# A change to a kernel

A Trainium2 kernel in raw Bass. Each change is traced through the code before it is run; then its result is given, and at the end why.

## The inputs

The reference program's inputs, by name, type and shape:

~~~text
x: float32 [16, 256, 256]
ctx_1024: float32 [16, 256, 256]
mask_BxSxS2_bf0: bool [16, 256, 256]
mask_SxS_ik1: int32 [256, 256]
L0_xattn_Wq: float32 [256, 1024]
L0_xattn_bq: float32 [1024]
L0_xattn_Wk: float32 [256, 1024]
L0_xattn_bk: float32 [1024]
L0_xattn_Wv: float32 [256, 1024]
L0_xattn_bv: float32 [1024]
L0_xattn_Wo: float32 [1024, 256]
L0_xattn_bo: float32 [256]
L0_xattn_gamma: float32 [256]
L0_xattn_beta: float32 [256]
L1_xattn_q_w: float32 [256, 256]
L1_xattn_q_b: float32 [256]
L1_xattn_k_w: float32 [256, 256]
L1_xattn_k_b: float32 [256]
L1_xattn_v_w: float32 [256, 256]
L1_xattn_v_b: float32 [256]
L1_xattn_o_w: float32 [256, 256]
L1_xattn_o_b: float32 [256]
L1_xattn_cq_w: float32 [256, 256]
L1_xattn_cq_b: float32 [256]
L1_xattn_ck_w: float32 [256, 256]
L1_xattn_ck_b: float32 [256]
L1_xattn_cv_w: float32 [256, 256]
L1_xattn_cv_b: float32 [256]
L1_xattn_co_w: float32 [256, 256]
L1_xattn_co_b: float32 [256]
L1_xattn_lin1_w: float32 [256, 1024]
L1_xattn_lin1_b: float32 [1024]
L1_xattn_lin2_w: float32 [1024, 256]
L1_xattn_lin2_b: float32 [256]
L1_xattn_ln1_g: float32 [256]
L1_xattn_ln1_b: float32 [256]
L1_xattn_ln2_g: float32 [256]
L1_xattn_ln2_b: float32 [256]
L1_xattn_ln3_g: float32 [256]
L1_xattn_ln3_b: float32 [256]
~~~

## The kernel

This version passes the check below. Parts that the changes do not touch are left out, as marked.

~~~python
from contextlib import ExitStack
import numpy as np
import concourse.bass as bass
from concourse import mybir
# ... lines 5 to 10 stand in the diff
P = 128
BATCH, TOK, D = 16, 256, 256
TT, DT = TOK // P, D // P
HEADS = 16
PAIRS, QUADS = HEADS // 2, HEADS // 4
DH0, DH1 = 64, D // HEADS
INNER = HEADS * DH0
FF = 1024
SLOT = 32
# ... lines 20 to 55 stand in the diff
        for g in range(n + LAG_T + 1):
            if g < n:
                if order[g] == ("C", 0):
# ... lines 59 to 65 stand in the diff
                    pending += tail_b[t[1]]
            waiting = []
            if pending:
                steps.append(pending.pop(0))
            if 0 <= g - LAG_R < n:
                steps.append(("R",) + order[g - LAG_R])
            if 0 <= g - LAG_T < n:
                name, p = order[g - LAG_T]
# ... lines 74 to 84 left out
class Body:
    def __init__(self, a, b, before=None):
        self.a, self.b, self.before = a, b, before
        self.steps = schedule(a is not None, b is not None)
        self.pairs = [s[1:] for s in self.steps if s[0] == "S"]
    def batch(self, name):
        return self.a if name in STREAM_A else self.b
    def slot(self, name, p, ring):
        return self.pairs.index((name, p)) % ring
    def earlier(self, step, back, same):
        mine = [s for s in self.steps if same(s)]
        i = mine.index(step) - back
        if i >= 0:
            return mine[i], self.batch(mine[i][1])
        if self.before is None:
            return None
        last = [s for s in schedule(True, False) if same(s)][i]
        assert last[1] in STREAM_A and last == [s for s in schedule(True, True) if same(s)][i]
        return last, self.before
def program(nc, io):
    with ExitStack() as ctx:
        def sb(name, shape, dt=F32):
            return ctx.enter_context(nc.sbuf_tensor(name, shape, dt))
        def sem(name):
            return ctx.enter_context(nc.semaphore(name))
        wq0, wk0, wv0 = (sb(n, [P, DT, INNER]) for n in ("wq0", "wk0", "wv0"))
        wo0 = sb("wo0", [P, INNER // P, D])
        w1 = {n: sb("w_" + n, [P, DT, D]) for n in ("q", "k", "v", "cq", "ck", "cv")}
        w1o = {n: sb("w_" + n, [P, QUADS, D]) for n in ("o", "co")}
# ... lines 114 to 125 stand in the diff
        mask_u8 = sb("mask_u8", [P, TT, TOK], U8)
# ... lines 127 to 144 stand in the diff
        xb_t = sb("xb_t", [P, DT, TOK])
        stats = {s: sb("stats_" + s, [P, TT, 6]) for s in "ab"}
# ... lines 147 to 152 stand in the diff
        ps_av = bank("ps_av")
        ps_gd = [bank("ps_gd0"), bank("ps_gd1")]
        ps_ga = bank("ps_ga")
        two = lambda t: t[:, :].rearrange("p (a n) -> p a n", a=2)
        w_in = {n: sem("w_in_" + n) for n in ("proj0", "out0", "attn1", "mlp", "small", "mask")}
        x_in, m_in = sem("x_in"), sem("m_in")
        out_done = sem("out_done")
        const_ready = sem("const_ready")
        dve_const = sem("dve_const")
        mask_read = sem("mask_read")
# ... lines 163 to 169 stand in the diff
        recipd = {s: sem("recipd_" + s) for s in att}
        normed = {s: sem("normed_" + s) for s in att}
        turned = {s: sem("turned_" + s) for s in att}
        pt_act = {s: sem("pt_act_" + s) for s in att}
        pt_dve = {s: sem("pt_dve_" + s) for s in att}
        weighed = {s: sem("weighed_" + s) for s in att}
# ... lines 176 to 182 stand in the diff
        res_ready = {n: sem("res_" + n) for n in ("x", "ln0", "ln1", "ln2")}
        tok_view = lambda t: t.rearrange("b (t p) d -> p b t d", p=P)
        x_d, c_d, m_d, o_d = (tok_view(io[n]) for n in
                              ("x", "ctx_1024", "mask_BxSxS2_bf0", "out"))
        wide = lambda n: io[n].rearrange("(k p) n -> p k n", p=P)
        column = lambda n: io[n].rearrange("(k p) -> p k", p=P)
        L0, L1 = "L0_xattn_", "L1_xattn_"
        def count(b, per, n):
            return b * per + n
        def jobs_of(name):
            return DVE_JOBS.get(name) or ACT_JOBS[name]
        ring = {**{n: (lambda s: s[0] == "J" and s[1] in DVE_JOBS) for n in DVE_JOBS},
                **{n: (lambda s: s[0] == "J" and s[1] in ACT_JOBS) for n in ACT_JOBS}}
        def bank_of(body, step):
            if step[1] in ACT_JOBS:
                return ps_ga
            mine = [s for s in body.steps if ring[step[1]](s)]
# ... lines 200 to 232 stand in the diff
            sp.dma_start(wo0[:, :, :], wide(L0 + "Wo")).then_inc(w_in["out0"], 16)
            for n in w1:
                sp.dma_start(w1[n][:, :, :], wide(f"{L1}{n}_w")).then_inc(w_in["attn1"], 16)
            sp.wait_ge(const_ready, 1)
            for n in w1o:
                src = io[f"{L1}{n}_w"].rearrange("(q j d) n -> j d q n", j=4, d=DH1)
                for j in range(4):
# ... lines 240 to 251 stand in the diff
            def wait_bank_free(body, step):
                last = body.earlier(step, 2 if step[1] in DVE_JOBS else 1, ring[step[1]])
                if last:
                    (_, name, i), b = last
                    pe.wait_ge(taken[name], count(b, jobs_of(name), i + 1))
            def product(out, lhs, rhs):
                n = len(lhs)
                for i in range(n):
# ... lines 260 to 279 left out
            def job(body, step):
                _, name, i = step
                b = body.batch(name)
                first = body.before is None
                ps = two(bank_of(body, step))
                wait_bank_free(body, step)
                if name == "xT":
                    pe.wait_ge(x_in, count(b, 32, 32))
# ... lines 288 to 290 left out
                elif name in ("q", "k"):
                    pe.wait_ge(taken["xT" if name == "q" else "cT"], count(b, 1, 1))
                    if first:
                        pe.wait_ge(w_in["proj0"], 48)
                    last = columns_out(ps, wq0 if name == "q" else wk0, 2 * i, x_t if name == "q" else c_t)
                elif name == "v":
                    pe.wait_ge(taken["cT"], count(b, 1, 1))
                    t, half = i // 2, i % 2
                    last = product(bank_of(body, step)[:, :], [c_t[:, d, t * P:(t + 1) * P] for d in range(DT)],
                                   [wv0[:, d, half * 512:half * 512 + 512] for d in range(DT)])
                elif name == "kc":
                    if first:
                        pe.wait_ge(w_in["attn1"], 16 * 14)
                    last = columns_out(ps, w1["ck"], 0, c_t)
                elif name == "vc":
                    if first:
                        pe.wait_ge(w_in["attn1"], 16 * 14)
                    last = tokens_out(ps, c_t, w1["cv"])
                elif name == "wo":
                    pe.wait_ge(ctx_out["A"], count(b, QUADS, QUADS))
                    if first:
# ... lines 312 to 321 stand in the diff
                    last = columns_out(ps, w1[{"qs": "q", "ks": "k", "qc": "cq"}[name]], 0, xb_t)
                elif name == "vs":
                    last = tokens_out(ps, xb_t, w1["v"])
                elif name in ("os", "oc"):
                    s = "B" if name == "os" else "C"
                    pe.wait_ge(ctx_out[s], count(b, QUADS, QUADS))
                    last = tokens_out(ps, ctx1, w1o["o" if name == "os" else "co"])
                elif name == "h":
                    pe.wait_ge(taken["x3T"], count(b, 1, 1))
                    if i == 0:
                        pe.wait_ge(w_in["mlp"], 32)
                    last = columns_out(ps, wl1, 2 * i, xb_t)
                elif name == "y":
                    pe.wait_ge(taken["h"], count(b, 4, 4))
                    last = tokens_out(ps, h_t, wl2)
                last.then_inc(filled[name], 1)
            def scores(body, step):
                _, s, p = step
                b = body.batch(s)
                if s == "A":
# ... lines 342 to 361 stand in the diff
                _, s, p = step
                b = body.batch(s)
                src = prob[:, body.slot(s, p, P_RING)]
                pe.wait_ge(normed[s], count(b, PAIRS, p + 1))
                last_pair = body.earlier(step, 1, lambda x: x[0] == "T")
                for e in range(2):
                    if last_pair:
                        (_, s0, p0), b0 = last_pair
                        pe.wait_ge((pt_act, pt_dve)[e][s0], count(b0, PAIRS, p0 + 1))
                    for kt in range(TT):
                        for qt in range(TT):
                            last = nc.tensor.transpose(two(ps_t[e])[:, kt, qt * P:(qt + 1) * P],
                                                       src[:, e, qt, kt * P:(kt + 1) * P], ident[:, :])
                    last.then_inc(turned[s], 1)
            def weigh(body, step):
                _, s, quad = step
                b = body.batch(s)
                pe.wait_ge(pt_act[s], count(b, PAIRS, 2 * quad + 2))
                pe.wait_ge(pt_dve[s], count(b, PAIRS, 2 * quad + 2))
# ... lines 381 to 387 stand in the diff
                    pe.wait_ge(ctx_out[s0], count(b0, QUADS, q0 + 1))
                if s == "A":
                    for j in range(2):
                        pt = prob_t[:, body.slot(s, 2 * quad + j, PT_RING)]
                        for kt in range(TT):
                            for e in range(2):
                                h = 4 * quad + 2 * j + e
                                last = nc.tensor.matmul(two(ps_av)[e * DH0:(e + 1) * DH0, j, :],
                                                        v0[:, kt, h * DH0:(h + 1) * DH0], pt[:, e, kt, :],
                                                        start=kt == 0, stop=kt == TT - 1)
# ... lines 398 to 406 stand in the diff
            pe.wait_ge(const_ready, 2)
            for body in bodies(pe):
                for step in body.steps:
                    {"J": job, "S": scores, "T": turn, "AV": weigh}.get(step[0], lambda *_: None)(body, step)
        @block.scalar
# ... lines 412 to 426 stand in the diff
                b = body.batch(name)
                if name not in ACT_JOBS:
# ... lines 429 to 440 stand in the diff
                                                ACT.Relu if name == "h" else ACT.Identity,
                                                bias=bias[:, c:c + 1])
                last.then_inc(taken[name], 1)
            def exps(body, step):
                _, s, p = step
                b = body.batch(s)
                slot = body.slot(s, p, P_RING)
                for e in range(2):
                    act.wait_ge(masked[s], count(b, HEADS, 2 * p + e + 1))
                    for t in range(TT):
                        tile = prob[:, slot, e, t, :]
                        last = nc.scalar.activation(tile, tile, ACT.Exp, bias=ext[:, slot, e, t:t + 1],
                                                    scale=-1.0, accum_out=sums[:, slot, e, t:t + 1])
                last.then_inc(exped[s], 1)
            def evac_turned(body, step):
                _, s, p = step
                act.wait_ge(turned[s], count(body.batch(s), HEADS, 2 * p + 1))
                nc.scalar.activation(prob_t[:, body.slot(s, p, PT_RING), 0], two(ps_t[0]),
                                     ACT.Copy).then_inc(pt_act[s], 1)
            def evac_weighed(body, step):
# ... lines 461 to 470 stand in the diff
                        step[0], lambda *_: None)(body, step)
        @block.vector
# ... lines 473 to 489 stand in the diff
                return value if isinstance(value, int) else dve.to_reg(value)
            def job(body, step):
                _, name, i = step
                b = body.batch(name)
                if name == "cT":
                    dve.wait_ge(m_in, count(b, 16, 16))
                    nc.vector.tensor_scalar(mask_a[:, :, :], mask_u8[:, :, :], 0.0, -BIG,
                                            ALU.not_equal, ALU.mult).then_inc(mask_read, 1)
                if name not in DVE_JOBS:
                    return
                bank = bank_of(body, step)
                ps = two(bank)
                dve.wait_ge(filled[name], count(b, jobs_of(name), i + 1))
# ... lines 503 to 547 stand in the diff
                last.then_inc(ln_dve[ln], 1)
            def layer_norm(body, step):
# ... lines 550 to 569 stand in the diff
                slot = body.slot(s, p, P_RING)
                if s == "A" and p == 0:
# ... lines 572 to 578 stand in the diff
                                "C": zero[:, :].to_broadcast([P, TOK])}[s]
                        last = nc.vector.tensor_tensor_reduce(
                            out=prob[:, slot, e, t, :], in0=two(ps_s[e])[:, t, :], in1=mask,
                            scale=-SCALE[s], scalar=BIG, op0=ALU.add, op1=ALU.min,
                            accum_out=ext[:, slot, e, t:t + 1])
                    last.then_inc(masked[s], 1)
            def reciprocals(body, step):
                _, s, p = step
                slot = body.slot(s, p, P_RING)
                dve.wait_ge(exped[s], count(body.batch(s), PAIRS, p + 1))
                nc.vector.reciprocal(recip[:, slot], sums[:, slot]).then_inc(recipd[s], 1)
            def evac_turned(body, step):
                _, s, p = step
                dve.wait_ge(turned[s], count(body.batch(s), HEADS, 2 * p + 2))
                nc.vector.tensor_copy(prob_t[:, body.slot(s, p, PT_RING), 1], two(ps_t[1])).then_inc(pt_dve[s], 1)
# ... lines 594 to 597 left out
        @block.gpsimd
        def _(pool):
            nc.gpsimd.memset(w1o["o"][:, :, :], 0.0).then_inc(pool_step, 1)
            pool.wait_ge(pool_step, 1)
            nc.gpsimd.memset(w1o["co"][:, :, :], 0.0).then_inc(const_ready, 1)
            pool.wait_ge(const_ready, 1)
            nc.gpsimd.memset(ident[:, :], 1.0).then_inc(pool_step, 1)
# ... lines 605 to 619 stand in the diff
                _, name, i = step
                b = body.batch(name)
                if name == "xT":
                    pool.wait_ge(x_in, count(b, 32, 32))
# ... lines 624 to 633 stand in the diff
                    nc.gpsimd.tensor_tensor(rstd[k][:, :], var_eps[k][:, :], minus_half[:, :],
# ... lines 635 to 648 stand in the diff
                pool.wait_ge(recipd[s], count(body.batch(s), PAIRS, p + 1))
                flat = prob[:, slot].rearrange("p e t k -> p (e t) k")
                nc.gpsimd.tensor_tensor(flat, flat,
                                        recip[:, slot].rearrange("p e t -> p (e t)").unsqueeze(2)
                                        .to_broadcast([P, 2 * TT, TOK]), ALU.mult).then_inc(normed[s], 1)
            for body in bodies(pool):
                for step in body.steps:
                    {"J": job, "LN": next_residual, "R": normalize}.get(
                        step[0], lambda *_: None)(body, step)
_OUT = (BATCH, TOK, D)
def kernel(**inputs):
# ... lines 660 to 663 left out
    io = {n: nc.dram_tensor(n, a.shape, mybir.dt.from_np(a.dtype), kind="ExternalInput").ap()
          for n, a in arrays.items()}
    io["out"] = nc.dram_tensor("out", _OUT, F32, kind="ExternalOutput").ap()
    program(nc, io)
    return run_bass_kernel_spmd(nc, [arrays], core_ids=[0]).results[0]["out"]
~~~

## The check

Each version is built for the chip and then run in the instruction-level simulator with its race detector on. The run must end, and the outputs must be finite and agree with the reference within bounds. A version can fail by a data race, a semaphore race, a deadlock, NaN or inf, wrong values, a read of memory that it has not written, or a refusal by the build. The simulator fills memory that was never written with NaN and refuses most reads of bytes that still belong to an earlier tile. The race detector takes semaphore waits and drains, with what follows from them, as order. Queue order serves between TensorE's matmuls and transposes, except in the row-tile case below; on another engine it does not order a compute instruction's write after an earlier compute instruction's read, whatever the distance. It also counts as data races, when nothing orders them, two engines on one PSUM bank and 32-partition quadrant, reads included; two matmuls from different row tiles of one tiling mode into one bank and quadrant; and two Pool instructions in which different Q7 cores both read or both write the same 16 partitions, the cores being counted from each operand's start partition. A wait on an engine's compute instruction covers its earlier compute instructions. Most reads of SBUF or PSUM bytes last written under another tensor's name are refused, padding included.

## Change 1, to the kernel above

~~~diff
--- before.py
+++ after.py
@@ -5,6 +5,7 @@
 ALU = mybir.AluOpType
 ACT = mybir.ActivationFunctionType
 F32 = mybir.dt.float32
+F32R = mybir.dt.float32r
 BF16 = mybir.dt.bfloat16
 I32 = mybir.dt.int32
 U8 = mybir.dt.uint8
@@ -20,36 +21,38 @@
 EPS = 1e-5
 BIG = 2.0 ** 127
 SCALE = {"A": DH0 ** -0.5, "B": DH1 ** -0.5, "C": DH1 ** -0.5}
-P_RING, PT_RING = 4, 3
+P_RING, PT_RING = 3, 3
 LAG_R, LAG_T = 1, 2
-DVE_JOBS = {"q": 4, "v": 4, "vc": 1, "wo": 1, "qs": 1, "vs": 1, "os": 1, "qc": 1, "oc": 1, "y": 1}
-ACT_JOBS = {"xT": 1, "cT": 1, "k": 4, "kc": 1, "x1T": 1, "ks": 1, "x2T": 1, "x3T": 1, "h": 4}
-STREAM_A = {"A", "q", "v", "vc", "wo", "xT", "cT", "k", "kc", "ln0"}
+DVE_JOBS = {"q": 4, "v": 4, "kc": 1, "wo": 1, "qs": 1, "ks": 1, "os": 1, "qc": 1, "oc": 1, "y": 1}
+ACT_JOBS = {"xT": 1, "cT": 1, "k": 4, "vc": 1, "x1T": 1, "vs": 1, "x2T": 1, "x3T": 1, "h": 4}
+STREAM_A = {"A", "q", "v", "vc", "wo", "xT", "cT", "k", "kc", "ln0", "load"}
+LN_STEPS = {"ln0": 3, "ln1": 3, "ln2": 3, "ln3": 5}
+Q0_RING = 2
 def schedule(a, b):
     job = lambda name, i=0: ("J", name, i)
-    qkv = [job(n, i) for i in range(4) for n in ("q", "k", "v")]
     pre, order, after = [], [], {}
-    def put(key, *steps):
-        after.setdefault(key, []).extend(steps)
-    if a:
-        pre += [job("xT"), job("cT")] + (qkv[:4] if b else qkv)
-    if b:
-        pre += [job("x1T"), job("qs"), job("ks"), job("vs")]
     quad = lambda n, i: [(n, 2 * i), (n, 2 * i + 1)]
     if a and b:
+        pre = [job("xT"), job("cT"), ("IO", "load", 0), job("q", 0), job("x1T"), job("k", 0),
+               job("qs"), job("ks"), ("DMA", "B", 0), job("vs"), job("q", 1), job("k", 1),
+               job("v", 0), job("v", 1), job("v", 2)]
         order = sum((quad("B", i) for i in range(4)), [])
-        order += quad("A", 0) + quad("A", 1)
-        order += quad("C", 0) + quad("C", 1) + quad("A", 2) + quad("C", 2) + quad("C", 3) + quad("A", 3)
-        for i, step in enumerate(qkv[4:]):
-            put(("S", "B", i), step)
+        order += quad("A", 0) + quad("A", 1) + sum((quad("C", i) for i in range(4)), [])
+        order += quad("A", 2) + quad("A", 3)
+        after = {("B", 1): [job("v", 3)], ("B", 3): [job("k", 2)], ("B", 5): [job("k", 3)],
+                 ("A", 1): [job("q", 2)], ("A", 3): [job("q", 3)]}
     elif a:
+        pre = [job("xT"), job("cT"), ("IO", "load", 0), job("q", 0), job("k", 0), job("q", 1),
+               job("k", 1)] + [job("v", i) for i in range(4)] + [job("k", 2), job("k", 3)]
         order = sum((quad("A", i) for i in range(4)), [])
+        after = {("A", 1): [job("q", 2)], ("A", 3): [job("q", 3)]}
     else:
-        order = sum((quad("B", i) for i in range(4)), []) + sum((quad("C", i) for i in range(4)), [])
+        pre = [job("x1T"), job("qs"), job("ks"), ("DMA", "B", 0), job("vs")]
+        order = sum((quad(n, i) for n in "BC" for i in range(4)), [])
     steps = list(pre)
-    tail_b = {"B": [job("os"), ("LN", "ln1", 0), job("x2T"), job("qc")],
+    tail_b = {"B": [job("os"), ("LN", "ln1", 0), job("x2T"), job("qc"), ("DMA", "C", 0)],
               "C": [job("oc"), ("LN", "ln2", 0), job("x3T"), job("h", 0), job("h", 1), job("h", 2),
-                    job("h", 3), job("y"), ("LN", "ln3", 0)]}
+                    job("h", 3), job("y"), ("LN", "ln3", 0), ("IO", "store", 0)]}
     def attend(order):
         n = len(order)
         waiting, pending = [], []
@@ -59,7 +62,7 @@
                     steps.extend(pending)
                     pending = []
                 steps.append(("S",) + order[g])
-                steps.extend(after.get(("S",) + order[g], []))
+                steps.extend(after.get(order[g], []))
             for t in waiting:
                 steps.append(t)
                 if t[2] == QUADS - 1 and t[1] in tail_b:
@@ -114,12 +117,11 @@
         wl1 = sb("wl1", [P, DT, FF])
         wl2 = sb("wl2", [P, FF // P, D])
         col = {n: sb("col_" + n, [P, k]) for n, k in
-               (("bq0", 8), ("bk0", 8), ("q", DT), ("k", DT), ("cq", DT), ("ck", DT), ("l1", FF // P))}
+               (("bq0", 8), ("bk0", 8), ("bv0", 8), ("q", DT), ("k", DT), ("cq", DT), ("ck", DT),
+                ("l1", FF // P), ("g0", DT), ("b0", DT), ("g1", DT), ("b1", DT), ("g2", DT), ("b2", DT))}
         row = {n: sb("row_" + n, [P, k]) for n, k in
-               (("bv0", INNER), ("bo0", D), ("v", D), ("o", D), ("cv", D), ("co", D), ("l2", D),
-                ("g0", D), ("b0", D), ("g1", D), ("b1", D), ("g2", D), ("b2", D), ("g3", D), ("b3", D))}
+               (("bo0", D), ("v", D), ("cv", D), ("g0", D), ("b0", D), ("g1", D), ("b1", D), ("g2", D), ("b2", D), ("g3", D), ("b3", D))}
         ident = sb("ident", [P, P])
-        head_rows = sb("head_rows", [P, P // DH1])
         zero = sb("zero", [P, 1])
         minus_half, eps = sb("minus_half", [P, TT]), sb("eps", [P, TT])
         x_tok, c_tok = sb("x_tok", [P, TT, D]), sb("c_tok", [P, TT, D])
@@ -127,18 +129,20 @@
         mask_a = sb("mask_a", [P, TT, TOK], BF16)
         mask_b = sb("mask_b", [P, TT, TOK], BF16)
         x_t, c_t = sb("x_t", [P, DT, TOK]), sb("c_t", [P, DT, TOK])
-        qz0 = sb("qz0", [P, HEADS, TOK])
+        qz0 = sb("qz0", [P, Q0_RING * HEADS // 4, TOK])
         k0_ctx = sb("k0_ctx", [P, PAIRS, TOK])
         v0 = sb("v0", [P, TT, INNER])
         prob = sb("prob", [P, P_RING, 2, TT, TOK])
         prob_t = sb("prob_t", [P, PT_RING, 2, TT, TOK])
         ext, sums, recip = (sb(n, [P, P_RING, 2, TT]) for n in ("ext", "sums", "recip"))
-        q1 = sb("q1", [P, DT, TOK])
-        qz1 = sb("qz1", [P, HEADS, TOK])
-        h_t = qz1[:, 0:FF // P, :]
-        k_t = {"B": sb("k_self", [P, DT, TOK]), "C": sb("k_cross", [P, DT, TOK])}
-        v_pad = {"B": sb("v_self", [P, TT, HEADS, SLOT]), "C": sb("v_cross", [P, TT, HEADS, SLOT])}
+        qk = sb("qk", [P, DT, TOK])
+        k_hl = {"B": sb("k_self_hl", [P, 2, DT, TOK]), "C": sb("k_cross_hl", [P, 2, DT, TOK])}
+        k4 = sb("k4", [P, PAIRS, TOK], F32R)
+        q4 = sb("q4", [P, HEADS, TOK], F32R)
+        h_t = sb("h_t", [P, FF // P, TOK])
+        v1 = {"B": sb("v_self", [P, TT, D + DH1]), "C": sb("v_cross", [P, TT, D + DH1])}
         ctx1 = sb("ctx1", [P, QUADS, TOK])
+        q_hl = sb("q_hl", [P, 2, DT, TOK])
         y_a, y_b = sb("y_a", [P, TT, D]), sb("y_b", [P, TT, D])
         res_a, res_ab, res_b = (sb(n, [P, TT, D]) for n in ("res_a", "res_ab", "res_b"))
         y_out = sb("y_out", [P, TT, D])
@@ -147,6 +151,8 @@
         mv = {s: sb("mv_" + s, [P, TT, 2]) for s in "ab"}
         rstd = {s: sb("rstd_" + s, [P, TT]) for s in "ab"}
         var_eps = {s: sb("var_eps_" + s, [P, TT]) for s in "ab"}
+        landing = {n: prob[:, 0, 0, 0, :] if i == 0 else prob[:, 0, 0, 1, :] if i == 1 else prob[:, 0, 1, 0, :]
+                   for i, n in enumerate(("o", "co", "l2"))}
         bank = lambda n: ctx.enter_context(nc.psum_tensor(n, [P, 512], F32))
         ps_s = [bank("ps_s0"), bank("ps_s1")]
         ps_t = [bank("ps_t0"), bank("ps_t1")]
@@ -163,7 +169,8 @@
         mask_b_ready = sem("mask_b_ready")
         pool_step = sem("pool_step")
         att = "ABC"
-        small = len(col) + len(row)
+        small = len(col) + len(row) + 3
+        SPREAD = 16 * 12
         scored = {s: sem("scored_" + s) for s in att}
         masked = {s: sem("masked_" + s) for s in att}
         exped = {s: sem("exped_" + s) for s in att}
@@ -176,7 +183,10 @@
         ctx_out = {s: sem("ctx_out_" + s) for s in att}
         filled = {n: sem("filled_" + n) for n in {**DVE_JOBS, **ACT_JOBS}}
         taken = {n: sem("taken_" + n) for n in {**DVE_JOBS, **ACT_JOBS}}
-        q_spread = {s: sem("q_spread_" + s) for s in "BC"}
+        q_split = {s: sem("q_split_" + s) for s in "BC"}
+        k_split = {s: sem("k_split_" + s) for s in "BC"}
+        spread = {s: [sem(f"spread_{s}{g}") for g in range(4)] for s in "BC"}
+        v_ready = {s: sem("v_ready_" + s) for s in "BC"}
         lns = ("ln0", "ln1", "ln2", "ln3")
         ln_dve = {n: sem("dve_" + n) for n in lns}
         ln_rstd = {n: sem("rstd_" + n) for n in lns}
@@ -200,33 +210,50 @@
             return ps_gd[mine.index(step) % 2]
         LN_AFTER = {"wo": "ln0", "os": "ln1", "oc": "ln2", "y": "ln3"}
         LN_ROWS = {"ln0": ("g0", "b0"), "ln1": ("g1", "b1"), "ln2": ("g2", "b2"), "ln3": ("g3", "b3")}
-        NEXT_BIAS = {"ln0": "o", "ln1": "co", "ln2": "l2"}
-        def bodies(eng):
+        def bodies(eng, peel_last=False):
             yield Body(0, None)
-            with eng.Fori(0, BATCH - 1) as it:
+            with eng.Fori(0, BATCH - 1 - peel_last) as it:
                 yield Body(it + 1, it, before=it)
+            if peel_last:
+                yield Body(BATCH - 1, BATCH - 2, before=BATCH - 2)
             yield Body(None, BATCH - 1, before=BATCH - 1)
         block = ctx.enter_context(nc.Block())
         @block.sync
         def _(sp):
-            def load_x(b):
-                sp.dma_start(x_tok[:, :, :], x_d[:, b]).then_inc(x_in, 16)
-                sp.dma_start(c_tok[:, :, :], c_d[:, b]).then_inc(x_in, 16)
-            def load_mask(b):
-                sp.dma_start(mask_u8[:, :, :], m_d[:, b]).then_inc(m_in, 16)
-            def load_next(b):
-                sp.wait_ge(filled["cT"], count(b, 1, 0))
-                sp.wait_ge(res_ready["x"], count(b, 1, 0))
-                sp.dma_start(x_tok[:, :, :].unsqueeze(1), x_d[:, bass.ds(b, 1)]).then_inc(x_in, 16)
-                sp.dma_start(c_tok[:, :, :].unsqueeze(1), c_d[:, bass.ds(b, 1)]).then_inc(x_in, 16)
-                sp.wait_ge(mask_read, count(b, 1, 0))
-                sp.dma_start(mask_u8[:, :, :].unsqueeze(1), m_d[:, bass.ds(b, 1)]).then_inc(m_in, 16)
-            def store(b):
+            def load(body, step):
+                b = body.a
+                if isinstance(b, int) and b == BATCH - 1:
+                    return
+                sp.wait_ge(filled["cT"], count(b, 1, 1))
+                sp.wait_ge(res_ready["x"], count(b, 1, 1))
+                sp.dma_start(x_tok[:, :, :].unsqueeze(1), x_d[:, bass.ds(b + 1, 1)]).then_inc(x_in, 16)
+                sp.dma_start(c_tok[:, :, :].unsqueeze(1), c_d[:, bass.ds(b + 1, 1)]).then_inc(x_in, 16)
+                sp.wait_ge(mask_read, count(b, 1, 1))
+                sp.dma_start(mask_u8[:, :, :].unsqueeze(1), m_d[:, bass.ds(b + 1, 1)]).then_inc(m_in, 16)
+            def store(body, step):
+                b = body.b
                 sp.wait_ge(ln_dve["ln3"], count(b, 5, 5))
                 sp.dma_start(o_d[:, bass.ds(b, 1)], y_out[:, :, :].unsqueeze(1)).then_inc(out_done, 16)
-            load_x(0)
-            load_mask(0)
-            sp.dma_start(q1[:, :, :].bitcast(I32), io["mask_SxS_ik1"].rearrange("(t p) k -> p t k", p=P)
+            def spread_rows(body, step):
+                s = step[1]
+                b = body.b
+                sp.wait_ge(q_split[s], count(b, 2, 2))
+                sp.wait_ge(k_split[s], count(b, 2, 2))
+                for g in range(4):
+                    for block in range(4):
+                        rows = slice(32 * block, 32 * block + 32)
+                        sp.dma_start(k4[rows, g:PAIRS:4, :].bitcast(F32),
+                                     k_hl[s][32 * g:32 * g + 32, block % 2]
+                                     ).then_inc(spread[s][g], 16)
+                        for e in range(2):
+                            rows = slice(32 * block + 16 * e, 32 * block + 16 * e + 16)
+                            sp.dma_start(q4[rows, 2 * g + e:HEADS:8, :].bitcast(F32),
+                                         q_hl[32 * g + 16 * e:32 * g + 16 * e + 16, block // 2]
+                                         ).then_inc(spread[s][g], 16)
+            sp.dma_start(x_tok[:, :, :], x_d[:, 0]).then_inc(x_in, 16)
+            sp.dma_start(c_tok[:, :, :], c_d[:, 0]).then_inc(x_in, 16)
+            sp.dma_start(mask_u8[:, :, :], m_d[:, 0]).then_inc(m_in, 16)
+            sp.dma_start(qk[:, :, :].bitcast(I32), io["mask_SxS_ik1"].rearrange("(t p) k -> p t k", p=P)
                          ).then_inc(w_in["mask"], 16)
             for w, n in ((wq0, "Wq"), (wk0, "Wk"), (wv0, "Wv")):
                 sp.dma_start(w[:, :, :], wide(L0 + n)).then_inc(w_in["proj0"], 16)
@@ -240,12 +267,14 @@
                     sp.dma_start(w1o[n][j * SLOT:j * SLOT + DH1, :, :], src[j]).then_inc(w_in["attn1"], 16)
             sp.dma_start(wl1[:, :, :], wide(L1 + "lin1_w")).then_inc(w_in["mlp"], 16)
             sp.dma_start(wl2[:, :, :], wide(L1 + "lin2_w")).then_inc(w_in["mlp"], 16)
-            load_next(1)
-            with sp.Fori(2, BATCH) as b:
-                load_next(b)
-                store(b - 2)
-            store(BATCH - 2)
-            store(BATCH - 1)
+            for body in bodies(sp, peel_last=True):
+                for step in body.steps:
+                    if step[:2] == ("IO", "load"):
+                        load(body, step)
+                    elif step[:2] == ("IO", "store"):
+                        store(body, step)
+                    elif step[0] == "DMA":
+                        spread_rows(body, step)
             sp.wait_ge(out_done, 16 * BATCH + 16)
         @block.tensor
         def _(pe):
@@ -312,10 +341,10 @@
                         pe.wait_ge(w_in["out0"], 16)
                     last = tokens_out(ps, k0_ctx, wo0)
                 elif name == "x1T":
-                    pe.wait_ge(ln_dve["ln0"], count(b, 5, 5))
+                    pe.wait_ge(ln_dve["ln0"], count(b, 3, 3))
                     last = transposes(ps, y_a)
                 elif name in ("x2T", "x3T"):
-                    pe.wait_ge(ln_dve["ln1" if name == "x2T" else "ln2"], count(b, 5, 5))
+                    pe.wait_ge(ln_dve["ln1" if name == "x2T" else "ln2"], count(b, 3, 3))
                     last = transposes(ps, y_b)
                 elif name in ("qs", "ks", "qc"):
                     pe.wait_ge(taken["x2T" if name == "qc" else "x1T"], count(b, 1, 1))
@@ -342,20 +371,19 @@
                     pe.wait_ge(taken["q"], count(b, 4, p // 2 + 1))
                     pe.wait_ge(taken["k"], count(b, 4, p // 2 + 1))
                 else:
-                    pe.wait_ge(q_spread[s], count(b, 2, p // 4 + 1))
-                    if s == "B":
-                        pe.wait_ge(taken["ks"], count(b, 1, 1))
-                    else:
-                        pe.wait_ge(taken["kc"], count(b, 1, 1))
+                    pe.wait_ge(spread[s][p % 4], count(b, SPREAD, SPREAD))
                 last_pair = body.earlier(step, 1, lambda x: x[0] == "S")
                 for e in range(2):
                     if last_pair:
                         (_, s0, p0), b0 = last_pair
                         pe.wait_ge(masked[s0], count(b0, HEADS, 2 * p0 + e + 1))
                     h = 2 * p + e
-                    q, k = (qz0, k0_ctx[:, p, :]) if s == "A" else (qz1, k_t[s][:, h // 8, :])
+                    if s == "A":
+                        q, k = qz0[:, h % (4 * Q0_RING), :], k0_ctx[:, p, :]
+                    else:
+                        q, k = q4[:, h, :], k4[:, p, :]
                     for t in range(TT):
-                        last = nc.tensor.matmul(two(ps_s[e])[:, t, :], q[:, h, t * P:(t + 1) * P], k,
+                        last = nc.tensor.matmul(two(ps_s[e])[:, t, :], q[:, t * P:(t + 1) * P], k,
                                                 start=True, stop=True)
                     last.then_inc(scored[s], 1)
             def turn(body, step):
@@ -381,7 +409,7 @@
                 if s == "A":
                     pe.wait_ge(taken["v"], count(b, 4, 4))
                 else:
-                    pe.wait_ge(taken["vs" if s == "B" else "vc"], count(b, 1, 1))
+                    pe.wait_ge(v_ready[s], count(b, 1, 1))
                 last_quad = body.earlier(step, 1, lambda x: x[0] == "AV")
                 if last_quad:
                     (_, s0, q0), b0 = last_quad
@@ -398,9 +426,10 @@
                 else:
                     for kt in range(TT):
                         for j in range(4):
+                            h = 4 * quad + j
                             pt = prob_t[:, body.slot(s, 2 * quad + j // 2, PT_RING)]
                             last = nc.tensor.matmul(ps_av[j * SLOT:(j + 1) * SLOT, 0:TOK],
-                                                    v_pad[s][:, kt, 4 * quad + j, :], pt[:, j % 2, kt, :],
+                                                    v1[s][:, kt, h * DH1:h * DH1 + SLOT], pt[:, j % 2, kt, :],
                                                     start=kt == 0, stop=kt == TT - 1,
                                                     tile_position=(0, j * SLOT))
                 last.then_inc(weighed[s], 1)
@@ -412,15 +441,22 @@
         def _(act):
             act.dma_start(col["bq0"][:, :], column(L0 + "bq"), allow_slow_non_contiguous=True).then_inc(w_in["small"], 16)
             act.dma_start(col["bk0"][:, :], column(L0 + "bk"), allow_slow_non_contiguous=True).then_inc(w_in["small"], 16)
+            act.dma_start(col["bv0"][:, :], column(L0 + "bv"), allow_slow_non_contiguous=True
+                          ).then_inc(w_in["small"], 16)
+            for n, src in (("g0", L0 + "gamma"), ("b0", L0 + "beta"), ("g1", L1 + "ln1_g"),
+                           ("b1", L1 + "ln1_b"), ("g2", L1 + "ln2_g"), ("b2", L1 + "ln2_b")):
+                act.dma_start(col[n][:, :], column(src), allow_slow_non_contiguous=True
+                              ).then_inc(w_in["small"], 16)
             for n in ("q", "k", "cq", "ck"):
                 act.dma_start(col[n][:, :], column(f"{L1}{n}_b"), allow_slow_non_contiguous=True).then_inc(w_in["small"], 16)
             act.dma_start(col["l1"][:, :], column(L1 + "lin1_b"), allow_slow_non_contiguous=True).then_inc(w_in["small"], 16)
-            for n, src in (("bv0", L0 + "bv"), ("bo0", L0 + "bo"), ("v", L1 + "v_b"), ("o", L1 + "o_b"),
-                           ("cv", L1 + "cv_b"), ("co", L1 + "co_b"), ("l2", L1 + "lin2_b"),
+            for n, src in (("bo0", L0 + "bo"), ("v", L1 + "v_b"), ("cv", L1 + "cv_b"),
                            ("g0", L0 + "gamma"), ("b0", L0 + "beta"), ("g1", L1 + "ln1_g"),
                            ("b1", L1 + "ln1_b"), ("g2", L1 + "ln2_g"), ("b2", L1 + "ln2_b"),
                            ("g3", L1 + "ln3_g"), ("b3", L1 + "ln3_b")):
                 act.dma_start(row[n][:, :], io[src].partition_broadcast(P)).then_inc(w_in["small"], 16)
+            for n, src in (("o", L1 + "o_b"), ("co", L1 + "co_b"), ("l2", L1 + "lin2_b")):
+                act.dma_start(landing[n], io[src].partition_broadcast(P)).then_inc(w_in["small"], 16)
             act.wait_ge(w_in["small"], 16 * small)
             def job(body, step):
                 _, name, i = step
@@ -429,12 +465,23 @@
                     return
                 ps = two(ps_ga)
                 act.wait_ge(filled[name], count(b, jobs_of(name), i + 1))
-                if name in ("xT", "cT", "x1T", "x2T", "x3T"):
-                    out = {"xT": x_t, "cT": c_t}.get(name, xb_t)
-                    nc.scalar.activation(out[:, :, :], ps, ACT.Copy).then_inc(taken[name], 1)
+                if name in ("xT", "cT"):
+                    nc.scalar.activation((x_t if name == "xT" else c_t)[:, :, :], ps,
+                                         ACT.Copy).then_inc(taken[name], 1)
                     return
-                out, bias = {"k": (k0_ctx, col["bk0"]), "kc": (k_t["C"], col["ck"]),
-                             "ks": (k_t["B"], col["k"]), "h": (h_t, col["l1"])}[name]
+                if name in ("vs", "vc"):
+                    nc.scalar.activation(v1["B" if name == "vs" else "C"][:, :, 0:D], ps,
+                                         ACT.Copy).then_inc(taken[name], 1)
+                    return
+                if name in ("x1T", "x2T", "x3T"):
+                    n = str(int(name[1]) - 1)
+                    for d in range(DT):
+                        last = nc.scalar.activation(xb_t[:, d, :], ps[:, d, :], ACT.Identity,
+                                                    bias=col["b" + n][:, d:d + 1],
+                                                    scale=col["g" + n][:, d:d + 1])
+                    last.then_inc(taken[name], 1)
+                    return
+                out, bias = (k0_ctx, col["bk0"]) if name == "k" else (h_t, col["l1"])
                 for m in range(2):
                     c = 2 * i + m
                     last = nc.scalar.activation(out[:, c, :], ps[:, m, :],
@@ -461,10 +508,13 @@
                 _, s, quad = step
                 act.wait_ge(weighed[s], count(body.batch(s), QUADS, quad + 1))
                 if s == "A":
-                    out, src = k0_ctx[:, 2 * quad:2 * quad + 2, :], two(ps_av)
+                    for j in range(2):
+                        c = 2 * quad + j
+                        last = nc.scalar.activation(k0_ctx[:, c, :], two(ps_av)[:, j, :], ACT.Identity,
+                                                    bias=col["bv0"][:, c:c + 1])
+                    last.then_inc(ctx_out[s], 1)
                 else:
-                    out, src = ctx1[:, quad, :], ps_av[:, 0:TOK]
-                nc.scalar.activation(out, src, ACT.Copy).then_inc(ctx_out[s], 1)
+                    nc.scalar.activation(ctx1[:, quad, :], ps_av[:, 0:TOK], ACT.Copy).then_inc(ctx_out[s], 1)
             for body in bodies(act):
                 for step in body.steps:
                     {"J": job, "S": exps, "T": evac_turned, "AV": evac_weighed}.get(
@@ -473,17 +523,19 @@
         def _(dve):
             dve.wait_ge(w_in["small"], 16 * small)
             for n in "BC":
-                nc.vector.memset(v_pad[n][:, :, :, DH1:SLOT], 0.0)
-            nc.vector.memset(qz0[DH0:P, 0:HEADS:2, :], 0.0)
-            nc.vector.memset(qz0[0:DH0, 1:HEADS:2, :], 0.0)
+                nc.vector.memset(v1[n][:, :, D:D + DH1], 0.0)
+            nc.vector.memset(qz0[DH0:P, 0:4 * Q0_RING:2, :], 0.0)
+            nc.vector.memset(qz0[0:DH0, 1:4 * Q0_RING:2, :], 0.0)
+            nc.vector.memset(q4[:, :, :], 0.0)
+            for n, bias in (("b0", "o"), ("b1", "co"), ("b2", "l2")):
+                nc.vector.tensor_tensor(row[n][:, :], row[n][:, :], landing[bias], ALU.add)
             nc.vector.memset(eps[:, :], EPS)
             nc.vector.memset(minus_half[:, :], -0.5)
             nc.vector.memset(zero[:, :], 0.0).then_inc(out_done, 16)
             dve.wait_ge(out_done, 16)
             nc.vector.memset(mv["a"][:, :, :], 0.0).then_inc(dve_const, 1)
-            dve.wait_ge(const_ready, 3)
             dve.wait_ge(w_in["mask"], 16)
-            nc.vector.tensor_scalar(mask_b[:, :, :], q1[:, :, :].bitcast(I32), 0.0, -BIG,
+            nc.vector.tensor_scalar(mask_b[:, :, :], qk[:, :, :].bitcast(I32), 0.0, -BIG,
                                     ALU.not_equal, ALU.mult).then_inc(mask_b_ready, 1)
             dve.wait_ge(mask_b_ready, 1)
             def held(value):
@@ -503,45 +555,40 @@
                 if name == "q":
                     for e in range(2):
                         r = slice(e * DH0, (e + 1) * DH0)
+                        first = 4 * (i % Q0_RING) + e
                         bias = col["bq0"][r, 2 * i:2 * i + 2].unsqueeze(2).to_broadcast([DH0, 2, TOK])
-                        last = nc.vector.tensor_tensor(qz0[r, 4 * i + e:4 * i + 4:2, :], ps[r], bias, ALU.add)
+                        last = nc.vector.tensor_tensor(qz0[r, first:first + 3:2, :], ps[r], bias, ALU.add)
                     last.then_inc(taken[name], 1)
                 elif name == "v":
                     t, half = i // 2, i % 2
-                    cols = slice(half * 512, half * 512 + 512)
-                    nc.vector.tensor_tensor(v0[:, t, cols], bank[:, :], row["bv0"][:, cols],
-                                            ALU.add).then_inc(taken[name], 1)
-                elif name in ("vs", "vc"):
-                    s, bias = ("B", row["v"]) if name == "vs" else ("C", row["cv"])
-                    for t in range(TT):
-                        last = nc.vector.tensor_tensor(
-                            v_pad[s][:, t, :, 0:DH1], ps[:, t, :].rearrange("p (h d) -> p h d", h=HEADS),
-                            bias[:, :].rearrange("p (h d) -> p h d", h=HEADS), ALU.add)
-                    last.then_inc(taken[name], 1)
-                elif name in ("qs", "qc"):
-                    s, bias = ("B", col["q"]) if name == "qs" else ("C", col["cq"])
-                    nc.vector.tensor_tensor(q1[:, :, :], ps, bias[:, :].unsqueeze(2).to_broadcast([P, DT, TOK]),
+                    nc.vector.tensor_copy(v0[:, t, half * 512:half * 512 + 512], bank[:, :]
+                                          ).then_inc(taken[name], 1)
+                elif name in ("qs", "qc", "ks", "kc"):
+                    s = "B" if name[1] == "s" else "C"
+                    bias = col[{"qs": "q", "qc": "cq", "ks": "k", "kc": "ck"}[name]]
+                    parts, done = (q_hl, q_split[s]) if name[0] == "q" else (k_hl[s], k_split[s])
+                    nc.vector.tensor_tensor(qk[:, :, :], ps, bias[:, :].unsqueeze(2).to_broadcast([P, DT, TOK]),
                                             ALU.add).then_inc(taken[name], 1)
                     dve.wait_ge(taken[name], count(b, 1, 1))
-                    for d in range(DT):
-                        nc.vector.tensor_tensor(
-                            qz1[:, 8 * d:8 * d + 8, :], q1[:, d, :].unsqueeze(1).to_broadcast([P, 8, TOK]),
-                            head_rows[:, :].unsqueeze(2).to_broadcast([P, 8, TOK]),
-                            ALU.mult).then_inc(q_spread[s], 1)
+                    nc.vector.tensor_copy(parts[:, 0].bitcast(F32R), qk[:, :, :]).then_inc(done, 1)
+                    dve.wait_ge(done, count(b, 2, 1))
+                    nc.vector.tensor_tensor(parts[:, 1].bitcast(F32R), qk[:, :, :], parts[:, 0],
+                                            ALU.subtract).then_inc(done, 1)
                 else:
                     residual(name, b, ps)
             def residual(name, b, ps):
                 ln = LN_AFTER[name]
                 k, y, res = ("a", y_a, res_a) if ln == "ln0" else ("b", y_b, {"ln1": res_ab}.get(ln, res_b))
                 before = {"ln0": "x", "ln1": "ln0", "ln2": "ln1", "ln3": "ln2"}[ln]
-                dve.wait_ge(res_ready[before], count(b, 1, 1))
+                n = 1 if before == "x" else 2
+                dve.wait_ge(res_ready[before], count(b, n, n))
                 nc.vector.tensor_tensor(y[:, :, :], ps, res[:, :, :], ALU.add).then_inc(taken[name], 1)
                 dve.wait_ge(taken[name], count(b, 1, 1))
                 for t in range(TT):
                     last = nc.vector.bn_stats(stats[k][:, t, :], y[:, t, :])
                 last.then_inc(ln_dve[ln], 1)
-                value = held(count(b, 5, 1))
-                dve.wait_ge(const_ready, 3)
+                value = held(count(b, LN_STEPS[ln], 1))
+                dve.wait_ge(dve_const, 1)
                 dve.wait_ge(ln_dve[ln], value)
                 for t in range(TT):
                     last = nc.vector.bn_aggr(mv[k][:, t, :], stats[k][:, t, :])
@@ -550,20 +597,19 @@
                 ln = step[1]
                 b = body.a if ln == "ln0" else body.b
                 k, y = ("a", y_a) if ln == "ln0" else ("b", y_b)
-                g, beta = (row[n][:, :].unsqueeze(1).to_broadcast([P, TT, D]) for n in LN_ROWS[ln])
                 dve.wait_ge(ln_rstd[ln], count(b, 2, 2))
                 for t in range(TT):
                     last = nc.vector.tensor_scalar(y[:, t, :], y[:, t, :], mv[k][:, t, 0:1],
                                                    rstd[k][:, t:t + 1], ALU.subtract, ALU.mult)
                 last.then_inc(ln_dve[ln], 1)
+                if ln != "ln3":
+                    return
+                g, beta = (row[n][:, :].unsqueeze(1).to_broadcast([P, TT, D]) for n in LN_ROWS[ln])
                 dve.wait_ge(ln_dve[ln], count(b, 5, 3))
                 nc.vector.tensor_tensor(y[:, :, :], y[:, :, :], g, ALU.mult).then_inc(ln_dve[ln], 1)
                 dve.wait_ge(ln_dve[ln], count(b, 5, 4))
-                out = y
-                if ln == "ln3":
-                    dve.wait_ge(out_done, count(b, 16, 16))
-                    out = y_out
-                nc.vector.tensor_tensor(out[:, :, :], y[:, :, :], beta, ALU.add).then_inc(ln_dve[ln], 1)
+                dve.wait_ge(out_done, count(b, 16, 16))
+                nc.vector.tensor_tensor(y_out[:, :, :], y[:, :, :], beta, ALU.add).then_inc(ln_dve[ln], 1)
             def extremes(body, step):
                 _, s, p = step
                 b = body.batch(s)
@@ -572,7 +618,7 @@
                     dve.wait_ge(mask_read, count(b, 1, 1))
                 for e in range(2):
                     value = held(count(b, HEADS, 2 * p + e + 1))
-                    dve.wait_ge(const_ready, 3)
+                    dve.wait_ge(dve_const, 1)
                     dve.wait_ge(scored[s], value)
                     for t in range(TT):
                         mask = {"A": mask_a[:, t, :], "B": mask_b[:, t, :],
@@ -605,15 +651,6 @@
             pool.wait_ge(pool_step, 2)
             nc.gpsimd.affine_select(out=ident[:, :], in_=ident[:, :], compare_op=ALU.is_equal, fill=0.0,
                                     base=0, pattern=[[-1, P]], channel_multiplier=1).then_inc(const_ready, 1)
-            pool.wait_ge(const_ready, 2)
-            nc.gpsimd.memset(head_rows[:, :], 1.0).then_inc(pool_step, 1)
-            pool.wait_ge(pool_step, 3)
-            nc.gpsimd.affine_select(out=head_rows[:, :], in_=head_rows[:, :], compare_op=ALU.is_ge, fill=0.0,
-                                    base=0, pattern=[[-DH1, P // DH1]], channel_multiplier=1).then_inc(pool_step, 1)
-            pool.wait_ge(pool_step, 4)
-            nc.gpsimd.affine_select(out=head_rows[:, :], in_=head_rows[:, :], compare_op=ALU.is_ge, fill=0.0,
-                                    base=DH1 - 1, pattern=[[DH1, P // DH1]],
-                                    channel_multiplier=-1).then_inc(const_ready, 1)
             pool.wait_ge(w_in["small"], 16 * small)
             pool.wait_ge(dve_const, 1)
             def job(body, step):
@@ -624,10 +661,16 @@
                     nc.gpsimd.tensor_tensor(res_a[:, :, :], x_tok[:, :, :],
                                             row["bo0"][:, :].unsqueeze(1).to_broadcast([P, TT, D]),
                                             ALU.add).then_inc(res_ready["x"], 1)
+                elif name in ("vs", "vc"):
+                    s, bias = ("B", row["v"]) if name == "vs" else ("C", row["cv"])
+                    pool.wait_ge(taken[name], count(b, 1, 1))
+                    nc.gpsimd.tensor_tensor(v1[s][:, :, 0:D], v1[s][:, :, 0:D],
+                                            bias[:, :].unsqueeze(1).to_broadcast([P, TT, D]),
+                                            ALU.add).then_inc(v_ready[s], 1)
                 elif name in LN_AFTER:
                     ln = LN_AFTER[name]
                     k = "a" if ln == "ln0" else "b"
-                    pool.wait_ge(ln_dve[ln], count(b, 5, 2))
+                    pool.wait_ge(ln_dve[ln], count(b, LN_STEPS[ln], 2))
                     nc.gpsimd.tensor_tensor(var_eps[k][:, :], mv[k][:, :, 1], eps[:, :],
                                             ALU.add).then_inc(ln_rstd[ln], 1)
                     pool.wait_ge(ln_rstd[ln], count(b, 2, 1))
@@ -635,14 +678,15 @@
                                             ALU.pow).then_inc(ln_rstd[ln], 1)
             def next_residual(body, step):
                 ln = step[1]
-                if ln not in NEXT_BIAS:
+                if ln == "ln3":
                     return
                 b = body.a if ln == "ln0" else body.b
                 y, out = (y_a, res_ab) if ln == "ln0" else (y_b, res_b)
-                pool.wait_ge(ln_dve[ln], count(b, 5, 5))
-                nc.gpsimd.tensor_tensor(out[:, :, :], y[:, :, :],
-                                        row[NEXT_BIAS[ln]][:, :].unsqueeze(1).to_broadcast([P, TT, D]),
-                                        ALU.add).then_inc(res_ready[ln], 1)
+                g, beta = (row[n][:, :].unsqueeze(1).to_broadcast([P, TT, D]) for n in LN_ROWS[ln])
+                pool.wait_ge(ln_dve[ln], count(b, 3, 3))
+                nc.gpsimd.tensor_tensor(out[:, :, :], y[:, :, :], g, ALU.mult).then_inc(res_ready[ln], 1)
+                pool.wait_ge(res_ready[ln], count(b, 2, 1))
+                nc.gpsimd.tensor_tensor(out[:, :, :], out[:, :, :], beta, ALU.add).then_inc(res_ready[ln], 1)
             def normalize(body, step):
                 _, s, p = step
                 slot = body.slot(s, p, P_RING)
~~~

### Trace

1. Hunks in order.
 - Constants and schedule: `P_RING` 4 to 3; `kc`, `ks` move to DVE, `vc`, `vs` to ACT; new IO and DMA steps.
 - Storage: `qz0` halves; `qz1`, `q1`, `head_rows` go; `qk`, `k_hl`, `q_hl`, `k4`, `q4`, `h_t`, `v1` and `landing` arrive.
 - Semaphores: `q_split`, `k_split`, `spread`, `v_ready`; `SPREAD` = 192.
 - SP: loads, stores and row spreading follow the bodies.
 - PE: scores read `q4`/`k4`; weigh reads `v1`; LN waits become 3.
 - ACT: affine at transposes, V copies, `bv0` added at A's context.
 - DVE: hi/lo splits, shorter layer norm, new memsets, `dve_const` wait.
 - Pool: V bias, two-step residual, `head_rows` build removed.

2. Space, in bytes per partition.
 - Weights 69632; columns 52*4 = 208; rows 11*1024 = 11264; ident 512; small constants 20. Running total 81636.
 - `x_tok`/`c_tok` 4096, masks 512+2048, `x_t`/`c_t` 4096, `qz0`+`k0_ctx`+`v0` 24576, `prob`+`prob_t` 24576, three statistics 144. Running total 141684.
 - `qk` 2048, `k_hl` 8192, `k4` 8192, `q4` 16384, `h_t` 8192, `v1` 4352, `ctx1` 4096, `q_hl` 4096. Running total 197236.
 - `y_a`/`y_b` 4096, residuals 6144, `y_out` 2048, `xb_t` 2048, LN statistics 160: 211732.
 - The Trainium skill's SBUF page gives about 208 KiB usable, 212992. About 1260 bytes remain; rounding small tensors to 32 bytes costs roughly half of that. It fits.

3. Is the spread layout right? Take p = 5, e = 1, h = 11. Channels start at 176, so d = 1 and row 48. Here g = 1: `k4[rows, g:PAIRS:4, :]` names pairs 1 and 5 from rows 32..63, d = 0 and 1. `q4[rows, 2 * g + e:HEADS:8, :]` names heads 3 and 11 from rows 48..63. Blocks carry k as hi, lo, hi, lo and q as hi, hi, lo, lo, so the 128-row contraction sums all four products. The other head's 16 rows are zero through `nc.vector.memset(q4[:, :, :], 0.0)`. Each g posts 4*(1+2) = 12 DMAs, 192 in all, equal to `SPREAD`. The values are right.

4. Do the spread DMAs overwrite live `q4`/`k4`? The C spread waits `q_split["C"]`, reached after `qc`, x2T, ln1 and `os`; `os` waits `ctx_out["B"]` at 4 per batch, so every B score is over. The next B spread follows x1T, hence `wo`, which PE issues after the C scores in the two-stream body. The DMA reads of `q_hl` are covered too, since PE waits all four `spread` semaphores before those scores finish. Closed.

5. `qz0` ring of two: q job 2 writes heads 0..3's slots. It stands after ("A", 1), so `filled["q"]` for it comes from PE matmuls after the scores of pairs 0 and 1. Job 3 follows ("A", 3) likewise. `first:first + 3:2` yields two heads. Closed by the `filled` wait.

6. `v1`: the last head reads columns 240..271 of 272; 256..271 were zeroed. The extra 16 output rows per slot hold finite neighbour values and meet zero rows of `w1o`. ACT writes, Pool adds after `taken[name]`, PE waits `v_ready`. Closed.

7. `landing` lies in `prob` slot 0. DVE reads it after `w_in["small"]`; `dve.wait_ge(out_done, 16)` waits on a later DVE memset, covering those reads before any score writes `prob`. The counts agree: three extra DMAs and `small = len(col) + len(row) + 3`. Closed.

8. LN counts: bn_stats, bn_aggr and the tensor_scalar make 3 for ln0 to ln2; ln3 adds two. Pool posts two `res_ready` increments and the residual waits `count(b, n, n)` with n = 2, or 1 for "x". Biases o, co and l2 are folded into the beta rows. Agreement throughout.

9. Operand forms: the F32R splits are rounded by a DVE copy and a DVE subtract written through `bitcast(F32R)`. The spread DMAs name F32 on both sides, so SP performs no cast, which the Trainium skill's DMA page confines to GpSimd. The Trainium skill does not say whether the builder objects to F32R matmul inputs delivered by a DMA; that stays a small uncertainty.

10. The shared scratch `qk`. Each of qs, ks, qc, kc runs on DVE:
 - `nc.vector.tensor_tensor(qk[:, :, :], ps, ...)`, incrementing `taken[name]`, then a wait on it;
 - `nc.vector.tensor_copy(parts[:, 0].bitcast(F32R), qk[:, :, :]).then_inc(done, 1)`, then `dve.wait_ge(done, count(b, 2, 1))`;
 - the subtract, reading `qk` and `parts[:, 0]`, with `.then_inc(done, 1)` and no wait after it.
 Question: what orders the qs subtract's read of `qk` before the ks write of `qk`? In the two-stream body the schedule is `job("qs"), job("ks"), ("DMA", "B", 0)`, so no DVE work lies between them.

11. The only DVE wait before the ks write is `dve.wait_ge(filled["ks"], ...)`. PE's ks product waits x1T's `taken` and the bank. The DVE ring runs q0, qs, ks, so `earlier(step, 2, ...)` returns q0, and PE waits only `taken["q"]` at q0's count. That covers nothing after q0's write. Even a wait on `taken["qs"]` would cover only the first qs instruction, not its subtract.

12. Does another wait see `q_split["B"]` at 2? The printed waits on it are DVE's own, for `count(b, 2, 1)`, and SP's for `count(b, 2, 2)`. SP's stands in the DMA step, and its results return to PE only at the B scores, after ks. For b = 0 in the first trip of the loop: `q_split["B"]` reaches 1 after the copy and DVE proceeds; the subtract will make it 2; DVE then waits `filled["ks"]` >= 1, which PE can raise earlier; then it writes `qk`. Nothing observes 2.

13. Is queue order enough? The check states that outside TensorE it does not order a write after an earlier read, whatever the distance. The Trainium skill's VectorE page likewise calls the DRAIN a start-to-start gap and not a visibility fence. The mask setup takes the precaution: after reading `qk` bitcast to I32, `dve.wait_ge(mask_b_ready, 1)` follows. The split has no such wait, so the pair is unordered.

14. Reach: body 0 has no qs or ks, so the first pair occurs in the first loop trip, and it recurs every trip. The final B-only body also runs qs then ks; its two-back job is the previous body's last-but-one or last DVE job, again before the subtract. The kc write lies in lines left out and changes nothing here.

15. Weighing: space, counts, layout and ring reuse close. The `qk` write after an unobserved read is unordered on every schedule and needs no odd timing. Nothing printed stops the run earlier. The forecast is a data race on `qk` between the qs subtract and the ks bias add; the F32R refusal is the lesser alternative.

Verdict before the run: it fails with a data race (chance of passing: 12 in 100).

### Result

The version was refused by the build.

~~~text
AssertionError: memset: ap has dtype dt.float32r, which MEMSET cannot write (the compiler back end fails NEFF generation with NCC_IXCG864, an ISA check); memset a float32 bitcast of the access pattern instead, ap.bitcast(dt.float32), which fills it with the constant's float32 bits (a float32r matmul truncates the low 12 mantissa bits of whatever the tile holds)
  line 711, in kernel: program(nc, io)
  line 522, in program: @block.vector
  line 529, in _: nc.vector.memset(q4[:, :, :], 0.0)
~~~

## Trying a fix

The message says that MEMSET cannot write float32r, at `nc.vector.memset(q4[:, :, :], 0.0)`. The change set this off by declaring `q4 = sb("q4", [P, HEADS, TOK], F32R)` and passing the tensor uncast. The zeros must stay, because the spread fills only 16 rows of each 32-row block per head. A repair can give the memset a float32 view; zero has the same bits there, and the matmuls keep F32R. The other printed memsets write no F32R tensor. The refusal came before any run, so steps 10 to 13 stay open: the qs subtract reads `qk` and the ks add overwrites it with no wait on `q_split["B"]` at 2. A wait on `done` after the subtract supplies that order for all four users of `qk`, without a second scratch tensor.

~~~diff
--- before.py
+++ after.py
@@ -527,5 +527,5 @@
             nc.vector.memset(qz0[DH0:P, 0:4 * Q0_RING:2, :], 0.0)
             nc.vector.memset(qz0[0:DH0, 1:4 * Q0_RING:2, :], 0.0)
-            nc.vector.memset(q4[:, :, :], 0.0)
+            nc.vector.memset(q4[:, :, :].bitcast(F32), 0.0)
             for n, bias in (("b0", "o"), ("b1", "co"), ("b2", "l2")):
                 nc.vector.tensor_tensor(row[n][:, :], row[n][:, :], landing[bias], ALU.add)
@@ -575,4 +575,5 @@
                     nc.vector.tensor_tensor(parts[:, 1].bitcast(F32R), qk[:, :, :], parts[:, 0],
                                             ALU.subtract).then_inc(done, 1)
+                    dve.wait_ge(done, count(b, 2, 2))
                 else:
                     residual(name, b, ps)
~~~

The bitcast gives MEMSET a float32 output over the same bytes. The new wait sees the subtract's own increment, since each job adds two to `done` per batch, so it cannot deadlock and orders the next `qk` write after the read. No increment or space total changes. The remaining risk is a second refusal, of F32R matmul operands filled through F32 views, or a fault that rests on left-out lines; a pass is somewhat more likely. Chance of passing: 66 in 100.

The patched version passed the check.

The run confirms that the patched version builds and passes the check, but it was not run on a chip. The bitcast cures the refusal by giving MEMSET a float32 output; the zero bits stay the same. The added wait was not tried alone, and no run showed the `qk` race. Another place for that wait is just before the next `qk` write.

## Why change 1 failed

The deciding rule comes from the message alone: MEMSET may not write a float32r destination. An access pattern takes the dtype of its tensor unless it is bitcast. Before the change the kernel declared no float32r tensor, so every memset was legal.

The wait added in the second hunk does not bear on the refusal. Its rule is the check's own: outside TensorE, queue order does not order a write after an earlier read. Before the change `q1` was rewritten only by qs and qc, and the B scores between them waited for both `q_spread` increments.

The trace in hindsight. Step 9 went wrong. Under "Operand forms" it examined the F32R splits and the spread DMAs and left only matmul inputs as "a small uncertainty"; the memset's operand was never tested. Step 3 had quoted the memset for its values alone, and step 2 had listed `q4` without its dtype. The DMAs into `k4` and `q4` carry `.bitcast(F32)` while the memset does not: that contrast marked the line to question.

Step 15's statement that nothing printed stops the run earlier fell with it. The `qk` race is real by the check's stated rule, though no run showed it; the patched version closes it with one wait after the subtract. Step 14 leaves kc to unseen lines, and its place in the schedule is indeed unseen, yet the diff prints its `qk` write.

To carry over. When a change declares a tensor float32r, check the dtype of every instruction that writes it, memsets included: the message here says MEMSET cannot write float32r and needs a float32 bitcast.
